# Griffin recurrent block with gated MLP, then layer-normed ReLU MLP

A Trainium2 kernel in raw Bass, and a series of changes to it. Each change is traced through the code, then its result is given.

The kernel walks 4096 tokens as eight chunks of 512, each with eight blocks of the hidden dimension, so 64 units run through `gate_up` and `down`, and most of them through `mlp_up` and `mlp_down`. PE does the products in eight PSUM banks, ACT evaluates the table functions and most high halves, the vector engine does most of the convolution, residual sums and layer-norm steps, the scans and the low halves, and Pool does the root-mean-square scales and several copies and sums. Weights and activations are kept as a high float32r part plus a low remainder, and `hi_split[n]` and `lo_split[n]` count the finished pieces of each weight. Chunks zero and one use unsplit weights for part of the mixing while the splits are still being made; on PE, ACT and the vector engine `first_period` covers the first eight units and `round_of` the rest. Order between engines, and between dependent instructions of ACT, the vector engine or Pool, comes from counted semaphore waits.

## The inputs

The reference program's inputs, by name, type and shape:

~~~text
L0_attn_x: float32 [4, 1024, 256]
L0_attn_norm1_w: float32 [256]
L0_attn_Wx: float32 [256, 256]
L0_attn_Wy: float32 [256, 256]
L0_attn_conv_w: float32 [4, 256]
L0_attn_conv_b: float32 [256]
L0_attn_Wi: float32 [256, 256]
L0_attn_Wa: float32 [256, 256]
L0_attn_lam: float32 [256]
L0_attn_Wo: float32 [256, 256]
L0_attn_norm2_w: float32 [256]
L0_attn_Wg: float32 [256, 1024]
L0_attn_Wu: float32 [256, 1024]
L0_attn_Wd: float32 [1024, 256]
L0_ffn_W1: float32 [256, 1024]
L0_ffn_b1: float32 [1024]
L0_ffn_W2: float32 [1024, 256]
L0_ffn_b2: float32 [256]
~~~

## The kernel

This version passes the check below. Parts that the changes do not touch are left out, as marked.

~~~python
from contextlib import ExitStack
import concourse.bass as bass
from concourse import mybir
FP32 = mybir.dt.float32
FP32R = mybir.dt.float32r
ACT = mybir.ActivationFunctionType
ALU = mybir.AluOpType
P = 128
T = 512
TT = T // P
TAPS = 4
LOOKBACK = TAPS - 1
RMS_EPS = 1e-6
LN_EPS = 1e-5
C_CONST = 8.0
GATE_FLOOR = 1e-12
SLOTS = 2
LAG_UP = 10
LAG_DOWN = 11
DMA = 16
def griffin_mlp_kernel(nc, x, norm1_w, Wx, Wy, conv_w, conv_b, Wi, Wa, lam, Wo, norm2_w, Wg, Wu, Wd,
                       W1, b1, W2, b2, out):
    B, S, D = x.shape
    H = Wg.shape[1]
    KD = D // P
    KH = H // P
    PAIRS = TT // 2
    CHUNKS = B * S // T
    UNITS = CHUNKS * KH
# ... lines 30 to 33 left out
    with ctx:
        def sb(name, shape, dt=FP32):
            return ctx.enter_context(nc.sbuf_tensor(name, shape, dt))
        def sem(name):
            return ctx.enter_context(nc.semaphore(name))
# ... lines 39 to 43 left out
        WIDTH = KD * H
        raw_of = {}
        with nc.sbuf_tensor("first_tT", [P, 2, KD, T], FP32) as raw:
            first_tT = [raw[:, c, :, :] for c in range(2)]
        with nc.sbuf_tensor("raw_2", [P, WIDTH], FP32) as raw:
# ... lines 49 to 53 left out
        with nc.sbuf_tensor("raw_xyai", [P, 4, KD * D], FP32) as raw:
# ... lines 55 to 62 left out
        with nc.sbuf_tensor("raw_o", [P, KD * D], FP32) as raw:
            raw_of["o"] = raw[:, :]
        h1.append(sb("h1_1", [P, TT, D]))
        with nc.sbuf_tensor("raw_1", [P, WIDTH], FP32) as raw:
# ... lines 67 to 74 left out
        with nc.sbuf_tensor("raw_gud", [P, 3, WIDTH], FP32) as raw:
# ... lines 76 to 83 left out
        VECS = {"n1": 0, "cb": 2, "lam": 4, "n2": 6, "cw": 8, "b1": 16}
        NV = 16 + KH
# ... lines 86 to 102 left out
        psum = [ctx.enter_context(nc.psum_tensor(f"psum{i}", [P, T], FP32)) for i in range(8)]
        GATE, UP, DOWN, SECOND, MIX = 0, 1, 2, 4, 6
        def vec(name, m):
            return vecs[:, VECS[name] + m:VECS[name] + m + 1]
        pieces = {"x": 2, "y": 2, "a": 1, "i": 1, "o": 1, "g": 2, "u": 2, "d": 2, "1": 2, "2": 2}
        def piece(ap, n, k):
            width = KD * dram[n].shape[1] * (dram[n].shape[0] // D) // pieces[n]
            return ap[:, k * width:(k + 1) * width]
        def flat(tensor):
            return tensor[:, :, :].rearrange("p k n -> p (k n)")
        def pair_of(tile, q):
            return tile[:, 2 * q:2 * q + 2, :].rearrange("p t d -> p (t d)")
# ... lines 115 to 118 left out
        def x_squares(c):
            return c + 2
# ... lines 121 to 128 left out
        LAST = CHUNKS - 1
        STEPS = 2 * KH
# ... lines 131 to 279 left out
        def _(pe):
# ... lines 281 to 325 left out
            def raw_product(bank, n, moving, done):
                for m in range(KD):
                    for k in range(KD):
                        last = raw_step(psum[bank + m][:, :], n, m, k, moving)
                    last.then_inc(done, 1)
            def first_x(c):
                pe.wait_ge(first_tT_ready, 4 + 2 * c)
                raw_product(MIX, "x", first_tT[c], wx_done)
# ... lines 334 to 340 left out
            def first_out(bank):
                for q in range(PAIRS):
                    for k in range(KD):
                        if q == 0:
                            pe.wait_ge(hy_ready, k + 1)
                        for tt in (2 * q, 2 * q + 1):
                            last = nc.tensor.matmul(half_bank(bank, tt), gy[:, k, toks(tt)], raw_weight("o")[:, k, :],
                                                    start=k == 0 and tt % 2 == 0, stop=k == KD - 1,
                                                    skip_group_check=True)
                    last.then_inc(wo_done, 1)
# ... lines 351 to 390 left out
            def gate_up(r):
                c, m = divmod(r, KH)
                if m == 0:
                    pe.wait_ge(uT_lo_ready, 2 * c + 2)
                if r == 1:
                    pe.wait_ge(h1_ready, 2)
                elif r >= 2:
                    pe.wait_ge(gelu_ready, r - 1 if r < KH - 1 else r)
                if r == 0:
                    split_done("g")
                product(gate_bank(r)[:, :], "g", m, uT_hi, uT_lo).then_inc(gate_done, 1)
                if r == 0:
                    split_done("u")
                if r >= 2:
                    pe.wait_ge(gu_ready, r - 1 if r < KH - 1 else r)
                if r > LAG_UP:
                    pe.wait_ge(hid_hi_ready, r - LAG_UP)
                product(up_bank(r)[:, :], "u", m, uT_hi, uT_lo).then_inc(up_done, 1)
            def down(r):
                c, m = divmod(r, KH)
                pe.wait_ge(gu_lo_ready, r + 1)
                if r == 0:
                    pe.wait_ge(gy_ready, 2 * KD)
                elif m == 0:
                    pe.wait_ge(s1_ready, 2 * c)
                for tt in range(TT):
                    last = product_by_tokens(half_bank(DOWN, tt), "d", m, gu_hi[:, r % SLOTS, toks(tt)],
                                             gu_lo[:, r % SLOTS, toks(tt)], m == 0 and tt % 2 == 0, m == KH - 1)
                last.then_inc(d_done, 1)
# ... lines 420 to 497 left out
            def mlp_down(w):
                c, m = divmod(w, KH)
                pe.wait_ge(hid_lo_ready, w + 1)
                if m == 0 and c >= 1:
                    pe.wait_ge(s2_ready, 2 * c)
                for tt in range(TT):
                    last = product_by_tokens(half_bank(SECOND, tt), "2", m, hid_hi[:, w % SLOTS, toks(tt)],
                                             hid_lo[:, w % SLOTS, toks(tt)], m == 0 and tt % 2 == 0, m == KH - 1)
                last.then_inc(e_done, 1)
            def units(r):
                return 0 <= r < UNITS
            def first_period(r):
                gate_up(r)
                if r in (1, 5):
                    pe.wait_ge(hi_split["d"], 1 + r // 5)
                    pe.wait_ge(lo_split["d"], 1 + r // 5)
                if 1 <= r < KH - 1:
                    down(r - 1)
                if r == 3:
                    split_done("a", "i")
                    mix_decay(1)
                    mix_input(1)
                if r == 6:
                    pe.wait_ge(t_ready, 12)
                    transposed(normed, tT_done, bank=SECOND)
                if r == KH - 1:
                    split_done("o")
                    mix_out(1)
                    down(r - 1)
                    down(r)
                    split_done("x")
                    mix_x(2, [0])
                    transposed_by_pairs(normed, 1, u_ready, uT_done, SECOND, (0, 0))
                    mix_x(2, [1])
            def round_of(r):
                p, m = divmod(r, KH)
                n = p + 1
                mixing = n < CHUNKS
                if units(r):
                    gate_up(r)
                if mixing and m == 0 and p >= 2:
                    transpose_t(n)
                if mixing and m == 3 and p >= 1:
                    mix_decay(n)
                if mixing and m == 7 and p >= 1:
                    transpose_u(n)
                if units(r - 1) and r != KH:
                    down(r - 1)
                if mixing and m == 3 and p >= 1:
                    mix_input(n)
                if r == KH + 4:
                    split_done("y")
                if r == LAG_UP:
                    split_done("1")
                if r == LAG_DOWN:
                    split_done("2")
                if units(r - LAG_UP):
                    mlp_up(r - LAG_UP)
                if units(r - LAG_DOWN):
                    mlp_down(r - LAG_DOWN)
                if mixing and m == 0 and p >= 2:
                    mix_x(n)
                if m == 1 and 1 <= p <= CHUNKS:
                    transpose_x1(p - 1)
                if mixing and m == 4 and p >= 1:
                    mix_y(n)
                if mixing and m == 5 and p >= 1:
                    mix_out(n)
            def keep_running(times, bank):
                for _ in range(times):
                    nc.tensor.matmul(psum[bank][:, 0:P], ident[:, :], ident[:, :], start=True, stop=True)
            pe.wait_ge(ident_ready, 1)
            keep_running(8, SECOND)
            pe.wait_ge(vecs_loaded, 6 * DMA)
            nc.tensor.transpose(psum[UP][:, 0:NV], vec_rows[:, :], ident[0:NV, 0:NV]).then_inc(vecs_transposed, 1)
            keep_running(1, SECOND)
            transposed_by_pairs(normed, 0, t_ready, tT_done, MIX, (2, 3))
            pe.wait_ge(w_loaded["x"], DMA)
            first_x(0)
            keep_running(7, SECOND)
            pe.wait_ge(vecs_ready, 1)
            pe.wait_ge(w_loaded["a"], DMA)
            first_decay(GATE)
            pe.wait_ge(w_loaded["i"], DMA)
            raw_product(SECOND, "i", xb, wi_done)
            pe.wait_ge(tap_done, 2)
            pe.wait_ge(t_ready, 8)
            transposed(normed, tT_done)
            pe.wait_ge(w_loaded["y"], DMA)
            raw_product(DOWN, "y", first_tT[0], wy_done)
            first_x(1)
            pe.wait_ge(w_loaded["o"], DMA)
            pe.wait_ge(tanh_i_ready, KD)
            first_out(SECOND)
            pe.wait_ge(gy_ready, KD)
            raw_product(DOWN, "y", first_tT[1], wy_done)
            transposed_by_pairs(normed, 0, u_ready, uT_done, GATE, (0, 5))
            for r in range(KH):
                first_period(r)
            for r in range(KH, UNITS):
                round_of(r)
            down(UNITS - 1)
            last_second()
        @block.scalar
        def _(act):
            def square_first_x():
                for q in range(PAIRS):
                    act.wait_ge(x0_loaded[q], DMA)
                    for tt in (2 * q, 2 * q + 1):
                        last = nc.scalar.activation(flat(decay)[:, tt * D:(tt + 1) * D], xs[0][:, tt, :], ACT.Square,
                                                    accum_out=ss1[:, tt:tt + 1])
                    last.then_inc(x_squared, 1)
            def square_x(c):
                act.wait_ge(x_loaded[c % 2], (c // 2 + c % 2) * DMA)
                act.wait_ge(rms1_ms, x_squares(c - 1))
                if c >= 2:
                    act.wait_ge(h_ready, 2 if c == 2 else 2 * c)
                for tt in range(TT):
                    last = nc.scalar.activation(flat(decay)[:, tt * D:(tt + 1) * D], xs[c % 2][:, tt, :], ACT.Square,
                                                accum_out=ss1[:, tt:tt + 1])
                last.then_inc(x_squared, 1)
            def third_norm_t():
                act.wait_ge(uT_done, 2)
                act.wait_ge(rms1_rstd, x_squares(2))
                for tt in range(TT):
# ... lines 623 to 628 left out
            def split_hi_by_pairs(dst, c, bank, done, ready):
                for q in range(PAIRS):
                    act.wait_ge(done, 2 * c + q + 1)
                    nc.scalar.activation(dst[:, :, half(q)], pair_bank(bank, q), ACT.Copy).then_inc(ready, 1)
            def conv_start(c, m):
                act.wait_ge(wx_done, 2 * c + m + 1)
                if c >= 1:
                    act.wait_ge(hy_ready, 2 * c)
                nc.scalar.activation(xv[:, m, LOOKBACK:LOOKBACK + T], psum[MIX + m][:, :],
                                     ACT.Copy).then_inc(xraw_ready, 1)
                nc.scalar.activation(xb[:, m, :], psum[MIX + m][:, :], ACT.Identity, bias=vec("cb", m),
                                     scale=vec("cw", LOOKBACK * KD + m)).then_inc(tap_done, 1)
            def xb_hi(c, ms=range(KD)):
                for m in ms:
                    act.wait_ge(taps_added, taps_done(c, LOOKBACK - 1, m))
                    nc.scalar.activation(mT_hi[:, m, :], xb[:, m, :], ACT.Copy).then_inc(xb_hi_ready, 1)
            def tanh_decay(c, bank=MIX):
                act.wait_ge(x_squared, x_squares(2 if c == 1 else max(c, 1)))
                for m in range(KD):
                    act.wait_ge(wa_done, 2 * c + m + 1)
                    nc.scalar.activation(decay[:, m, :], psum[bank + m][:, :], ACT.Tanh,
                                         scale=0.5).then_inc(tanh_a_ready, 1)
            def tanh_input(c, bank=MIX):
                if c >= 1:
# ... lines 653 to 657 left out
            def exp_decay(c):
                for m in range(KD):
                    act.wait_ge(tanh_a_ready, 2 * c + m + 1)
                    nc.scalar.activation(decay[:, m, :], decay[:, m, :], ACT.Exp, bias=half_c[:, m:m + 1],
                                         scale=half_c[:, m:m + 1]).then_inc(a_ready, 1)
# ... lines 663 to 676 left out
            def gelu_y(c, bank=MIX):
                if c == 1:
                    act.wait_ge(wo_done, PAIRS)
                elif c >= 2:
                    act.wait_ge(hy_lo_ready, 2 * (c - 1))
                for m in range(KD):
                    act.wait_ge(wy_done, 2 * c + m + 1)
                    nc.scalar.activation(gy[:, m, :], psum[bank + m][:, :],
                                         ACT.Gelu_apprx_tanh).then_inc(gy_ready, 1)
# ... lines 686 to 701 left out
            def first_norm_u(c):
                act.wait_ge(tT_done, 4 + 2 * c)
                for q in range(PAIRS):
                    act.wait_ge(rms2_rstd, 2 * c + q + 1)
                    for tt in (2 * q, 2 * q + 1):
                        nc.scalar.activation(normed[:, tt, :], h1[c][:, tt, :], ACT.Copy,
                                             scale=rstd2[:, tt:tt + 1]).then_inc(u_ready, 1)
            def gelu_gate(r):
                act.wait_ge(gate_done, r + 1)
# ... lines 711 to 714 left out
            def relu(w):
# ... lines 716 to 720 left out
                nc.scalar.activation(hid_raw[:, w % SLOTS, :], bank[:, :], ACT.Relu,
                                     bias=vec("b1", m)).then_inc(relu_ready, 1)
                if w >= SLOTS:
                    act.wait_ge(e_done, w - SLOTS + 1)
                nc.scalar.activation(hid_hi[:, w % SLOTS, :], bank[:, :], ACT.Relu,
                                     bias=vec("b1", m)).then_inc(hid_hi_ready, 1)
            def step_relu(i):
                act.wait_ge(step_w1_done, i + 1)
# ... lines 729 to 732 left out
                nc.scalar.activation(hid_raw[:, i % SLOTS, step_cols(i)], step_bank(i), ACT.Relu,
                                     bias=vec("b1", i % KH)).then_inc(step_relu_ready, 1)
                if i < 4:
                    act.wait_ge(e_done, UNITS - KH - 1 + i % SLOTS)
                else:
                    act.wait_ge(step_e_done, i - 3)
                nc.scalar.activation(hid_hi[:, i % SLOTS, step_cols(i)], step_bank(i), ACT.Relu,
                                     bias=vec("b1", i % KH)).then_inc(step_hi_ready, 1)
            def weight_hi(n, norm=None, ks=None):
                act.wait_ge(w_loaded[n], DMA)
                for k in range(pieces[n]) if ks is None else ks:
                    dst, src = piece(flat(w_hi[n]), n, k), piece(raw_of[n], n, k)
                    if norm:
                        ins = nc.scalar.activation(dst, src, ACT.Copy, scale=vec(norm, k))
                    else:
                        ins = nc.scalar.activation(dst, src, ACT.Copy)
                    ins.then_inc(hi_split[n], 1)
            def units(r):
                return 0 <= r < UNITS
            def first_period(r):
                n = 1
                gelu_gate(r)
                if r == 0:
                    weight_hi("a")
                    weight_hi("i")
                    weight_hi("1", ks=[0])
                if r == 1:
                    weight_hi("1", ks=[1])
                    weight_hi("o")
                    xb_hi(n, [0])
                    weight_hi("2", ks=[0])
                    xb_hi(n, [1])
                if r == 2:
                    weight_hi("x", "n1")
                    weight_hi("y", "n1")
                    weight_hi("d", ks=[1])
                if r == 3:
                    weight_hi("2", ks=[1])
                    square_x(2)
                    act.preload_act_table(ACT.Exp)
                    tanh_decay(n)
                    exp_decay(n)
                    tanh_input(n)
                    square_decay(n)
                    act.preload_act_table(ACT.Gelu_apprx_tanh)
                if r == 4:
                    gate_scale(n)
                    act.preload_act_table(ACT.Gelu_apprx_tanh)
                if r == 5:
                    third_norm_t()
                if r == 6:
                    hy_hi(n)
                if r == 7:
                    act.wait_ge(lo_split["2"], pieces["2"])
                    split_hi(tT_hi, tT_done, tT_hi_ready, 2, bank=SECOND)
                    square_first_h1(n)
                    first_norm_u(n)
                    split_hi_by_pairs(uT_hi, n, SECOND, uT_done, uT_hi_ready)
# ... lines 791 to 831 left out
            nc.scalar.activation(vecs[:, :], psum[UP][:, 0:NV], ACT.Copy).then_inc(vecs_ready, 1)
            act.wait_ge(vecs_ready, 1)
            nc.scalar.activation(sp[:, 0, :], vecs[:, VECS["lam"]:VECS["lam"] + KD], ACT.Abs).then_inc(lam_abs, 1)
            act.wait_ge(lam_abs, 1)
            nc.scalar.activation(sp[:, 1, :], sp[:, 0, :], ACT.Exp, scale=-1.0).then_inc(lam_exp, 1)
            act.wait_ge(tT_done, 1)
            for f in range(KD):
                nc.scalar.activation(first_tT[0][:, f, half(0)], pair_bank(MIX, 0)[:, f, :], ACT.Copy,
                                     scale=vec("n1", f)).then_inc(first_tT_ready, 1)
            conv_start(0, 0)
            conv_start(0, 1)
            square_x(1)
            weight_hi("g", "n2")
            tanh_decay(0, bank=GATE)
            act.wait_ge(consts_ready, 1)
            exp_decay(0)
            tanh_input(0, bank=SECOND)
            gate_scale(0)
            act.preload_act_table(ACT.Gelu_apprx_tanh)
            gelu_y(0, bank=DOWN)
            weight_hi("u", "n2")
            conv_start(1, 0)
            conv_start(1, 1)
            square_first_h1(0)
            first_norm_u(0)
            split_hi_by_pairs(uT_hi, 0, GATE, uT_done, uT_hi_ready)
            gelu_y(1, bank=DOWN)
            weight_hi("d", ks=[0])
            act.wait_ge(lo_split["g"], pieces["g"])
            for r in range(KH):
                first_period(r)
            for r in range(KH, UNITS):
                round_of(r)
            for w in (UNITS - KH - 2, UNITS - KH - 1):
                relu(w)
            for q in range(PAIRS):
                act.wait_ge(x1T_done, 2 * LAST + q + 1)
                nc.scalar.activation(x1T_hi[:, :, half(q)], pair_bank(MIX, q), ACT.Copy).then_inc(x1T_hi_ready, 1)
            for i in range(STEPS):
                step_relu(i)
        @block.vector
        def _(dve):
            def split_lo(dst, hi, hi_ready, ready, c, bank=MIX):
                for f in range(KD):
                    dve.wait_ge(hi_ready, 2 * c + f + 1)
                    nc.vector.tensor_tensor(dst[:, f, :], psum[bank + f][:, :], hi[:, f, :].bitcast(FP32),
                                            ALU.subtract).then_inc(ready, 1)
# ... lines 879 to 883 left out
            def first_norm_t():
                for q in range(PAIRS):
                    dve.wait_ge(rms1_rstd, q + 1)
                    for tt in (2 * q, 2 * q + 1):
                        nc.vector.tensor_scalar(normed[:, tt, :], xs[0][:, tt, :], rstd1[:, tt:tt + 1], None,
                                                ALU.mult).then_inc(t_ready, 1)
            def squared_decay():
                dve.wait_ge(xtail_saved, 1)
                for m in range(KD):
                    dve.wait_ge(a_ready, m + 1)
                    nc.vector.tensor_tensor(xv[:, m, 0:T], decay[:, m, :], decay[:, m, :],
                                            ALU.mult).then_inc(a_squared, 1)
                    room(0, [m])
            def convolve_half(c, step, m):
                tap = LOOKBACK - 1 - step
                if step == 0:
                    dve.wait_ge(xhead_ready, c + 1)
                    dve.wait_ge(xraw_ready, 2 * c + m + 1)
                    dve.wait_ge(tap_done, 2 * c + m + 1)
                else:
                    dve.wait_ge(taps_added, taps_done(c, step - 1, m))
                nc.vector.scalar_tensor_tensor(
                    xb[:, m, :], xv[:, m, tap:tap + T], vec("cw", tap * KD + m), xb[:, m, :],
                    ALU.mult, ALU.add).then_inc(taps_added, 1)
            def convolve(c, step):
                for m in range(KD):
                    convolve_half(c, step, m)
# ... lines 911 to 920 left out
            def gated_input(c, ms=range(KD)):
                for m in ms:
                    dve.wait_ge(tanh_i_ready, 2 * c + m + 1)
                    nc.vector.scalar_tensor_tensor(inp[:, m, :], inp[:, m, :], 1.0, xb[:, m, :], ALU.add,
                                                   ALU.mult).then_inc(ix_ready, 1)
            def scan_input(c, m):
                dve.wait_ge(gate_ready, 2 * c + m + 1)
# ... lines 928 to 937 left out
            def gated(c, ms=range(KD)):
                for m in ms:
                    dve.wait_ge(h_ready, 2 * c + m + 1)
                    nc.vector.tensor_copy(h_last[:, m:m + 1], xv[:, m, T - 1:T]).then_inc(h_saved, 1)
                    dve.wait_ge(gy_ready, 2 * c + m + 1)
                    nc.vector.tensor_tensor(gy[:, m, :], gy[:, m, :], xv[:, m, 0:T],
                                            ALU.mult).then_inc(hy_ready, 1)
# ... lines 945 to 949 left out
            def add_mix(c, q, bank=MIX):
                dve.wait_ge(wo_done, 2 * c + q + 1)
                nc.vector.tensor_tensor(pair_of(h1[c % 2], q), psum[bank + q][:, :], pair_of(xs[c % 2], q),
                                        ALU.add).then_inc(h1_ready, 1)
# ... lines 954 to 964 left out
            def normalise(c, i, q, ready):
                row = rows[c % 2]
                dve.wait_ge(ln_rstd_ready[i], 2 * c + q + 1)
                for tt in (2 * q, 2 * q + 1):
                    nc.vector.tensor_scalar(row[:, tt, :], row[:, tt, :], ln_mv[i][:, tt, 0:1],
                                            ln_rstd[i][:, tt:tt + 1], ALU.subtract, ALU.mult).then_inc(ready, 1)
# ... lines 971 to 978 left out
            def second_sum(c):
                dve.wait_ge(e_done, 8 * c + 8)
                dve.wait_ge(b2_added, 4 * c + 4)
                for q in range(PAIRS):
                    total = pair_of(rows[c % 2], q)
                    nc.vector.tensor_tensor(total, psum[SECOND + q][:, :], total,
                                            ALU.add).then_inc(s2_ready, 1)
# ... lines 986 to 1016 left out
            def weight_lo(n, norm=None, ks=None):
                for k in range(pieces[n]) if ks is None else ks:
                    dve.wait_ge(hi_split[n], k + 1)
                    dst, src = piece(flat(w_lo[n]), n, k), piece(raw_of[n], n, k)
                    hi = piece(flat(w_hi[n]), n, k).bitcast(FP32)
                    if norm:
                        ins = nc.vector.scalar_tensor_tensor(dst, src, vec(norm, k), hi, ALU.mult, ALU.subtract)
                    else:
                        ins = nc.vector.tensor_tensor(dst, src, hi, ALU.subtract)
                    ins.then_inc(lo_split[n], 1)
            def units(r):
                return 0 <= r < UNITS
            def scan_both(c):
                for k in range(KD):
                    scan_input(c, k)
                for k in range(KD):
                    scan(c, k)
# ... lines 1034 to 1073 left out
                    gated(n, [1])
                if r == 7:
                    add_mix(n, 1)
                    split_lo(tT_lo, tT_hi, tT_hi_ready, tT_lo_ready, 0, bank=SECOND)
                    first_sum(0)
                    statistics(0, 0, 0, s1_ready)
                    split_lo_by_pairs(uT_lo, uT_hi, 1, SECOND, uT_hi_ready, uT_lo_ready)
                    statistics(0, 0, 1, s1_ready)
            def round_of(r):
                p, m = divmod(r, KH)
                n, f, s = p + 1, p - 1, p - 2
                mixing, first, second = n < CHUNKS, 0 <= f < CHUNKS, 0 <= s < CHUNKS
                if r == KH or m == 1 and f >= 1 and first:
                    normalise(f, 0, 0, x1_ready)
                    normalise(f, 0, 1, x1_ready)
                if m == 2 and first:
                    split_lo(x1T_lo, x1T_hi, x1T_hi_ready, x1T_lo_ready, f)
                if m == 3 and second:
                    second_sum(s)
                if m == 4 and second:
                    normalise(s, 1, 0, out_ready)
                    normalise(s, 1, 1, out_ready)
                if m == 5 and mixing:
                    scan_both(n)
                if m == 6 and mixing:
                    for q in range(PAIRS):
                        add_mix(n, q)
                if units(r):
                    gate_times_up(r)
                if mixing:
                    if m == 0 and p >= 2:
                        split_lo(tT_lo, tT_hi, tT_hi_ready, tT_lo_ready, n - 2)
                    if r == KH:
                        convolve_half(n, 0, 0)
                    if r == KH + 1:
                        convolve_half(n, 1, 0)
                    if m == 1 and p >= 2:
                        convolve(n, 0)
                    if m == 2:
                        xb_lo(n)
                    if m == 4:
                        gated_input(n)
                    if m == 5:
                        gated(n)
                        hy_lo(n)
                    if m == 7:
                        split_lo(uT_lo, uT_hi, uT_hi_ready, uT_lo_ready, n)
                if m == 3 and second:
                    statistics(s, 1, 0, s2_ready)
                if units(r):
                    gate_lo(r)
                if mixing:
                    if r == KH:
                        convolve_half(n, 0, 1)
                    if r == KH + 1:
                        convolve_half(n, 1, 1)
                        convolve(n, 2)
                    if m == 1 and p >= 2:
                        convolve(n, 1)
                        convolve(n, 2)
                    if m == 4:
                        room(n)
                if m == 0 and f >= 1 and first:
                    first_sum(f)
                    statistics(f, 0, 0, s1_ready)
                    statistics(f, 0, 1, s1_ready)
                if m == 3 and second:
                    statistics(s, 1, 1, s2_ready)
                if units(r - LAG_UP):
                    hidden_lo(r - LAG_UP)
            steps = 0
            def lam_stepped(ins):
                nonlocal steps
                steps += 1
                ins.then_inc(lam_step, 1)
                dve.wait_ge(lam_step, steps)
# ... lines 1150 to 1152 left out
            for f in range(KD):
                nc.vector.tensor_scalar(first_tT[0][:, f, half(1)], pair_bank(MIX, 1)[:, f, :], vec("n1", f), None,
                                        ALU.mult).then_inc(first_tT_ready, 1)
            lams = vecs[:, VECS["lam"]:VECS["lam"] + KD]
            e, z, s, poly = (sp[:, i, :] for i in (1, 2, 3, 4))
# ... lines 1158 to 1162 left out
            lam_stepped(nc.vector.tensor_scalar(poly, z, 1.0 / 17.0, None, ALU.mult))
            for odd in range(15, 5, -2):
                lam_stepped(nc.vector.scalar_tensor_tensor(poly, poly, 1.0 / odd, z, ALU.add, ALU.mult))
            for m in range(KD):
                for step in range(LOOKBACK):
                    convolve_half(0, step, m)
            for odd in range(5, 1, -2):
                lam_stepped(nc.vector.scalar_tensor_tensor(poly, poly, 1.0 / odd, z, ALU.add, ALU.mult))
            lam_stepped(nc.vector.scalar_tensor_tensor(poly, poly, 1.0, s, ALU.add, ALU.mult))
            lam_stepped(nc.vector.tensor_scalar(z, lams, 0.0, -0.5 * C_CONST, ALU.max, ALU.mult))
            nc.vector.scalar_tensor_tensor(half_c[:, :], poly, -C_CONST, z, ALU.mult,
                                           ALU.add).then_inc(consts_ready, 1)
            weight_lo("g", "n2", ks=[0])
            squared_decay()
            gated_input(0, [0])
            dve.wait_ge(tT_done, 4)
            for f in range(KD):
                nc.vector.tensor_scalar(first_tT[1][:, f, :], psum[MIX + f][:, :], vec("n1", f), None,
                                        ALU.mult).then_inc(first_tT_ready, 1)
            gated_input(0, [1])
            scan_both(0)
            gated(0)
            weight_lo("g", "n2", ks=[1])
            add_mix(0, 0, bank=SECOND)
            convolve_half(1, 0, 0)
            add_mix(0, 1, bank=SECOND)
            dve.wait_ge(rms2_rstd, 1)
            convolve_half(1, 0, 1)
            dve.wait_ge(rms2_rstd, 2)
            weight_lo("u", "n2", ks=[0])
            split_lo_by_pairs(uT_lo, uT_hi, 0, GATE, uT_hi_ready, uT_lo_ready)
            weight_lo("u", "n2", ks=[1])
            weight_lo("d", ks=[0])
            for r in range(KH):
                first_period(r)
            for r in range(KH, UNITS):
                round_of(r)
            dve.wait_ge(d_done, UNITS)
            dve.wait_ge(xh_ready, 2 * CHUNKS)
            dve.wait_ge(out_stored[LAST % 2], LAST // 2 * PAIRS * DMA)
            for q in range(PAIRS):
                nc.vector.tensor_tensor(pair_of(rows[LAST % 2], q), psum[DOWN + q][:, :], pair_of(h1[LAST % 2], q),
                                        ALU.add).then_inc(s1_ready, 1)
                statistics(LAST, 0, q, s1_ready)
            hidden_lo(UNITS - KH - 2)
# ... lines 1208 to 1214 left out
            for i in range(STEPS):
# ... lines 1216 to 1222 left out
                if i == 10:
                    dve.wait_ge(step_e_done, KH)
                    dve.wait_ge(b2_added, TT * CHUNKS)
                    total = pair_of(rows[LAST % 2], 0)
                    nc.vector.tensor_tensor(total, psum[DOWN][:, :], total, ALU.add).then_inc(s2_ready, 1)
                if i == 11:
                    statistics(LAST, 1, 0, s2_ready)
# ... lines 1230 to 1236 left out
        def _(pool):
            def first_rms(c, ss, squared, ms_done, rstd, rstd_ready):
                for q in range(PAIRS):
                    tiles = slice(2 * q, 2 * q + 2)
                    pool.wait_ge(squared, 2 * c + q + 1)
                    nc.gpsimd.tensor_scalar(rstd[:, tiles], ss[:, tiles], 1.0 / D, RMS_EPS, ALU.mult,
                                            ALU.add).then_inc(ms_done, 1)
                    pool.wait_ge(ms_done, 2 * c + q + 1)
                    nc.gpsimd.tensor_tensor(rstd[:, tiles], rstd[:, tiles], minus_half[:, tiles],
                                            ALU.pow).then_inc(rstd_ready, 1)
            def rms(count, ss, squared, ms_done, rstd, rstd_ready):
                pool.wait_ge(squared, count)
                nc.gpsimd.tensor_scalar(rstd[:, :], ss[:, :], 1.0 / D, RMS_EPS, ALU.mult,
                                        ALU.add).then_inc(ms_done, 1)
                pool.wait_ge(ms_done, count)
                nc.gpsimd.tensor_tensor(rstd[:, :], rstd[:, :], minus_half[:, :], ALU.pow).then_inc(rstd_ready, 1)
            def norm_t(c):
                if c == 1:
                    pool.wait_ge(tT_done, 2)
                elif c >= 2:
                    pool.wait_ge(uT_done, 2 * c)
                pool.wait_ge(rms1_rstd, x_squares(c))
                for tt in range(TT):
                    nc.gpsimd.tensor_scalar(normed[:, tt, :], xs[c % 2][:, tt, :], rstd1[:, tt:tt + 1], 0.0,
                                            ALU.mult, ALU.add).then_inc(t_ready, 1)
            def head(c):
                if c >= 1:
                    pool.wait_ge(hy_ready, 2 * c)
                if c % 2 == 0:
                    nc.gpsimd.memset(xv[:, :, 0:LOOKBACK], 0.0).then_inc(xhead_ready, 1)
                else:
                    pool.wait_ge(xtail_saved, c)
                    nc.gpsimd.tensor_copy(xv[:, :, 0:LOOKBACK], xtail[:, :, :]).then_inc(xhead_ready, 1)
            def tail(c):
                pool.wait_ge(xhead_ready, c + 1)
                pool.wait_ge(xraw_ready, 2 * c + 2)
                nc.gpsimd.tensor_copy(xtail[:, :, :], xv[:, :, T:T + LOOKBACK]).then_inc(xtail_saved, 1)
            def norm_u(c):
                rms(h1_squares(c), ss2, h1_squared, rms2_ms, rstd2, rms2_rstd)
                pool.wait_ge(tT_done, 2 * c + 2)
                pool.wait_ge(rms2_rstd, h1_squares(c))
                for tt in range(TT):
                    nc.gpsimd.tensor_scalar(normed[:, tt, :], h1[c % 2][:, tt, :], rstd2[:, tt:tt + 1], 0.0,
                                            ALU.mult, ALU.add).then_inc(u_ready, 1)
            def add_x_h1(c):
                pool.wait_ge(u_ready, 4 * c + 4)
                for q in range(PAIRS):
                    total = pair_of(h1[c % 2], q)
                    nc.gpsimd.tensor_tensor(total, total, pair_of(xs[c % 2], q), ALU.add).then_inc(xh_ready, 1)
            def ln_scale(c, i, q):
                pool.wait_ge(mv_done[i], 2 * c + q + 1)
                pair_rstd = ln_rstd[i][:, 2 * q:2 * q + 2]
                nc.gpsimd.tensor_scalar(pair_rstd, ln_mv[i][:, 2 * q:2 * q + 2, 1], 1.0, LN_EPS, ALU.mult,
                                        ALU.add).then_inc(ve_done[i], 1)
                pool.wait_ge(ve_done[i], 2 * c + q + 1)
                nc.gpsimd.tensor_tensor(pair_rstd, pair_rstd, minus_half[:, 0:2],
                                        ALU.pow).then_inc(ln_rstd_ready[i], 1)
            def add_b2(c):
                row = rows[c % 2]
                pool.wait_ge(x1T_done, 2 * c + 2)
                for tt in range(TT):
                    nc.gpsimd.tensor_tensor(row[:, tt, :], row[:, tt, :], b2_rows[:, :],
                                            ALU.add).then_inc(b2_added, 1)
            def gate_hi(r):
                pool.wait_ge(gu_ready, r + 1)
                if r >= SLOTS:
                    pool.wait_ge(d_done, r - SLOTS + 1)
                nc.gpsimd.tensor_scalar(gu_hi[:, r % SLOTS, :], gu_raw[:, r % SLOTS, :], 1.0, 0.0, ALU.mult,
                                        ALU.add).then_inc(gu_hi_ready, 1)
            def round_of(r):
                p, m = divmod(r, KH)
                n, f, s = p + 1, p - 1, p - 2
                mixing, first, second = n < CHUNKS, 0 <= f < CHUNKS, 0 <= s < CHUNKS
                if p == 0:
                    gate_hi(r)
                    if r == 3:
                        rms(x_squares(2), ss1, x_squared, rms1_ms, rstd1, rms1_rstd)
                    if r == 7:
                        first_rms(n, ss2, h1_squared, rms2_ms, rstd2, rms2_rstd)
                        add_x_h1(n)
                    return
                if r == KH:
                    for q in range(PAIRS):
                        ln_scale(0, 0, q)
                if mixing:
                    if m == 0:
                        head(n)
                    if m == 1:
                        tail(n)
                if r < UNITS:
                    gate_hi(r)
                if m == 0 and f >= 1 and first:
                    for q in range(PAIRS):
                        ln_scale(f, 0, q)
                if m == 3 and second:
                    for q in range(PAIRS):
                        ln_scale(s, 1, q)
                if m == 3 and first:
                    add_b2(f)
                if mixing:
                    if m == 6:
                        norm_u(n)
                        if n + 1 < CHUNKS:
                            rms(x_squares(n + 1), ss1, x_squared, rms1_ms, rstd1, rms1_rstd)
                    if m == 7:
                        if n + 1 < CHUNKS:
                            norm_t(n + 1)
                        add_x_h1(n)
            nc.gpsimd.memset(ident[:, :], 0.0).then_inc(ident_zero, 1)
            nc.gpsimd.memset(minus_half[:, :], -0.5)
            pool.wait_ge(ident_zero, 1)
            nc.gpsimd.affine_select(out=ident[:, :], in_=ident[:, :], compare_op=ALU.not_equal, fill=1.0,
                                    base=0, pattern=[[-1, P]], channel_multiplier=1).then_inc(ident_ready, 1)
            head(0)
            first_rms(0, ss1, x_squared, rms1_ms, rstd1, rms1_rstd)
            pool.wait_ge(t_ready, 4)
            rms(x_squares(1), ss1, x_squared, rms1_ms, rstd1, rms1_rstd)
            norm_t(1)
            tail(0)
            head(1)
            first_rms(0, ss2, h1_squared, rms2_ms, rstd2, rms2_rstd)
            add_x_h1(0)
            tail(1)
            pool.wait_ge(b2_loaded, DMA)
            for r in range(UNITS):
                round_of(r)
            for q in range(PAIRS):
                ln_scale(LAST, 0, q)
            add_b2(LAST)
            for q in range(PAIRS):
                ln_scale(LAST - 1, 1, q)
            ln_scale(LAST, 1, 0)
            for tt in (2, 3):
                pool.wait_ge(mv_done[1], 2 * LAST + tt)
                tile_rstd = ln_rstd[1][:, tt:tt + 1]
                nc.gpsimd.tensor_scalar(tile_rstd, ln_mv[1][:, tt:tt + 1, 1], 1.0, LN_EPS, ALU.mult,
                                        ALU.add).then_inc(ve_done[1], 1)
                pool.wait_ge(ve_done[1], 2 * LAST + tt)
                nc.gpsimd.tensor_tensor(tile_rstd, tile_rstd, minus_half[:, 0:1],
                                        ALU.pow).then_inc(ln_rstd_ready[1], 1)
_INS = ["L0_attn_x", "L0_attn_norm1_w", "L0_attn_Wx", "L0_attn_Wy", "L0_attn_conv_w", "L0_attn_conv_b",
        "L0_attn_Wi", "L0_attn_Wa", "L0_attn_lam", "L0_attn_Wo", "L0_attn_norm2_w", "L0_attn_Wg",
        "L0_attn_Wu", "L0_attn_Wd", "L0_ffn_W1", "L0_ffn_b1", "L0_ffn_W2", "L0_ffn_b2"]
_OUTS = [((4, 1024, 256), "float32")]
def kernel(**inputs):
# ... lines 1382 to 1387 left out
    for name in _INS:
        a = _np.ascontiguousarray(inputs[name])
        arrays[f"in_{name}_dram"] = a
        args.append(nc.dram_tensor(f"in_{name}_dram", a.shape, _mybir.dt.from_np(a.dtype), kind="ExternalInput").ap())
    for i, (shape, dtype) in enumerate(_OUTS):
        dt = _mybir.dt.from_np(_np.dtype(dtype))
        args.append(nc.dram_tensor(f"out_{i}_dram", shape, dt, kind="ExternalOutput").ap())
# ... lines 1395 to 1399 left out
~~~

## The check

Each version is built for the chip and then run in the instruction-level simulator with its race detector on. The run must end, and the outputs must be finite and agree with the reference within bounds. A version can fail by a data race (a PSUM bank conflict among them), a semaphore race, a deadlock, NaN or inf, wrong values, a read of memory that it has not written, or a refusal by the build. The simulator fills memory that was never written with NaN and refuses most reads of bytes that still belong to an earlier tile.

## Change 1, to the kernel above

~~~diff
--- before.py
+++ after.py
@@ -508,9 +508,11 @@
                 return 0 <= r < UNITS
             def first_period(r):
                 gate_up(r)
-                if r in (1, 5):
-                    pe.wait_ge(hi_split["d"], 1 + r // 5)
-                    pe.wait_ge(lo_split["d"], 1 + r // 5)
+                if r == 1:
+                    pe.wait_ge(hi_split["d"], pieces["d"])
+                    pe.wait_ge(lo_split["d"], 1)
+                if r == 5:
+                    pe.wait_ge(lo_split["d"], pieces["d"])
                 if 1 <= r < KH - 1:
                     down(r - 1)
                 if r == 3:
~~~

PE's `first_period` now waits at `r == 1` for both pieces of `hi_split["d"]` and one of `lo_split["d"]`, and at `r == 5` for both of `lo_split["d"]`. Two things are to be checked: whether `hi_split["d"]` can reach `pieces["d"]` without work PE issues after its `r == 1` wait, and whether every `down` reads only pieces of `w_lo["d"]` that the `lo_split["d"]` waits cover.

`hi_split["d"]` receives two increments, both from ACT: `weight_hi("d", ks=[0])` just before the first period, and `weight_hi("d", ks=[1])` under `if r == 2:` in ACT's `first_period`. The second call stands behind `gelu_gate(2)`, which opens with `act.wait_ge(gate_done, r + 1)`, a wait for 3. `gate_done` rises once per PE `gate_up`, and PE meets its new wait right after `gate_up(1)`, with two raised.

So at `r == 1` PE needs `hi_split["d"]` at 2 while it stands at 1. The missing increment is behind ACT's wait for a third `gate_done`. That third one comes from `gate_up(2)`, behind PE's wait. Each engine issues its own stream in order, so neither can step over its wait.

For the low half, `pieces["d"]` is 2 over eight blocks, four blocks a piece. `down(0)` to `down(3)` run at `r` 1 to 4 under `lo_split["d"]` 1, and `down(4)` runs at `r == 5` under 2. That cover is right, but PE never leaves `r == 1`.

Verdict: it deadlocks.

Result: the version deadlocked.

~~~text
DeadlockException: Deadlock detected!
simulate(): machine quiescent with 5 timeline(s) still parked — deadlock:
  Core 0: ACT waits for PE, PE waits for ACT.
  Core 0: ACT is stuck at I-4260 (EventSemaphore, just before kernel.py:715): gate_done (Sem189) is 2 and must be >= 3. PE I-280 (Matmult, kernel.py:285) would add 1, but comes 19 instructions after I-260, where PE is stuck; 61 more instructions would add to it.
  Core 0: PE is stuck at I-260 (EventSemaphore, just before kernel.py:291): w_d_hi_split (Sem119) is 1 and must be >= 2. ACT I-4269 (Activation, kernel.py:750) would add 1, but comes 6 instructions after I-4260, where ACT is stuck.
[cut]
~~~

## Change 2, to the kernel above

~~~diff
--- before.py
+++ after.py
@@ -1172,7 +1172,6 @@
             lam_stepped(nc.vector.tensor_scalar(z, lams, 0.0, -0.5 * C_CONST, ALU.max, ALU.mult))
             nc.vector.scalar_tensor_tensor(half_c[:, :], poly, -C_CONST, z, ALU.mult,
                                            ALU.add).then_inc(consts_ready, 1)
-            weight_lo("g", "n2", ks=[0])
             squared_decay()
             gated_input(0, [0])
             dve.wait_ge(tT_done, 4)
@@ -1182,13 +1181,11 @@
             gated_input(0, [1])
             scan_both(0)
             gated(0)
-            weight_lo("g", "n2", ks=[1])
             add_mix(0, 0, bank=SECOND)
             convolve_half(1, 0, 0)
             add_mix(0, 1, bank=SECOND)
-            dve.wait_ge(rms2_rstd, 1)
             convolve_half(1, 0, 1)
-            dve.wait_ge(rms2_rstd, 2)
+            weight_lo("g", "n2")
             weight_lo("u", "n2", ks=[0])
             split_lo_by_pairs(uT_lo, uT_hi, 0, GATE, uT_hi_ready, uT_lo_ready)
             weight_lo("u", "n2", ks=[1])
~~~

The vector engine now runs both pieces of `weight_lo("g", "n2")` after `convolve_half(1, 0, 1)`, and its two waits on `rms2_rstd` are removed. Two things are to be checked: whether every buffer the vector engine touches after the removed `rms2_rstd` waits is ordered by other semaphores, and whether `lo_split["g"]` reaches `pieces["g"]` without depending on work that ACT or PE holds behind it.

The removed waits ask for `rms2_rstd` 1 and 2, Pool's counts for `rstd2`. For these counts the reader of `rstd2` outside Pool is ACT's `first_norm_u`, under its own `act.wait_ge(rms2_rstd, 2 * c + q + 1)`. `convolve_half(1, 0, 1)` updates `xb[:, 1, :]` from `xv` after `xhead_ready` 2, `xraw_ready` 4 and `tap_done` 4. Each `weight_lo` piece waits for `hi_split[n]` at `k + 1` and is written once. PE reads `w_lo["g"]` in `gate_up(0)`, behind `uT_lo_ready` 2, which `split_lo_by_pairs` raises after those writes. Every buffer keeps an order.

ACT asks for `lo_split["g"]` 2 only after `gelu_y(1, bank=DOWN)`, and PE only inside `gate_up(0)`. Ahead of the two increments the vector engine needs `wo_done` 1 and 2 from `first_out`, and `tap_done` 4 from `conv_start(1, 1)`. That call needs `wx_done` 4 from `first_x(1)` and `hy_ready` 2 from `gated(0)`, which is earlier in the vector stream. `head(1)` supplies `xhead_ready` after `hy_ready` 2 and `xtail_saved` 1. `hi_split["g"]` 2 comes from ACT before `tanh_decay(0, bank=GATE)`. All suppliers precede both waits, so the count arrives.

Verdict: it passes the check.

Result: the version passed the check.

## Change 3, on top of change 2

This one passes the check and is taken as given; some later changes start from it.

~~~diff
--- before.py
+++ after.py
@@ -508,9 +508,11 @@
                 return 0 <= r < UNITS
             def first_period(r):
                 gate_up(r)
-                if r in (1, 5):
-                    pe.wait_ge(hi_split["d"], 1 + r // 5)
-                    pe.wait_ge(lo_split["d"], 1 + r // 5)
+                if r == 1:
+                    pe.wait_ge(hi_split["d"], pieces["d"])
+                    pe.wait_ge(lo_split["d"], 1)
+                if r == 5:
+                    pe.wait_ge(lo_split["d"], pieces["d"])
                 if 1 <= r < KH - 1:
                     down(r - 1)
                 if r == 3:
@@ -586,12 +588,14 @@
             pe.wait_ge(w_loaded["y"], DMA)
             raw_product(DOWN, "y", first_tT[0], wy_done)
             first_x(1)
+            pe.wait_ge(tanh_a_ready, KD)
+            keep_running(4, GATE)
             pe.wait_ge(w_loaded["o"], DMA)
             pe.wait_ge(tanh_i_ready, KD)
             first_out(SECOND)
             pe.wait_ge(gy_ready, KD)
             raw_product(DOWN, "y", first_tT[1], wy_done)
-            transposed_by_pairs(normed, 0, u_ready, uT_done, GATE, (0, 5))
+            transposed_by_pairs(normed, 0, u_ready, uT_done, GATE, (3, 5))
             for r in range(KH):
                 first_period(r)
             for r in range(KH, UNITS):
@@ -765,11 +769,9 @@
                 if r == 2:
                     weight_hi("x", "n1")
                     weight_hi("y", "n1")
-                    weight_hi("d", ks=[1])
                 if r == 3:
                     weight_hi("2", ks=[1])
                     square_x(2)
-                    act.preload_act_table(ACT.Exp)
                     tanh_decay(n)
                     exp_decay(n)
                     tanh_input(n)
@@ -841,7 +843,7 @@
             conv_start(0, 0)
             conv_start(0, 1)
             square_x(1)
-            weight_hi("g", "n2")
+            weight_hi("g", "n2", ks=[0])
             tanh_decay(0, bank=GATE)
             act.wait_ge(consts_ready, 1)
             exp_decay(0)
@@ -849,14 +851,15 @@
             gate_scale(0)
             act.preload_act_table(ACT.Gelu_apprx_tanh)
             gelu_y(0, bank=DOWN)
-            weight_hi("u", "n2")
+            weight_hi("g", "n2", ks=[1])
+            weight_hi("u", "n2", ks=[0])
             conv_start(1, 0)
             conv_start(1, 1)
             square_first_h1(0)
+            weight_hi("u", "n2", ks=[1])
             first_norm_u(0)
             split_hi_by_pairs(uT_hi, 0, GATE, uT_done, uT_hi_ready)
             gelu_y(1, bank=DOWN)
-            weight_hi("d", ks=[0])
             act.wait_ge(lo_split["g"], pieces["g"])
             for r in range(KH):
                 first_period(r)
@@ -1083,11 +1086,13 @@
                 p, m = divmod(r, KH)
                 n, f, s = p + 1, p - 1, p - 2
                 mixing, first, second = n < CHUNKS, 0 <= f < CHUNKS, 0 <= s < CHUNKS
-                if r == KH or m == 1 and f >= 1 and first:
+                if m == 1 and first:
                     normalise(f, 0, 0, x1_ready)
                     normalise(f, 0, 1, x1_ready)
                 if m == 2 and first:
                     split_lo(x1T_lo, x1T_hi, x1T_hi_ready, x1T_lo_ready, f)
+                if m == 2 and p == 1:
+                    convolve(n, 2)
                 if m == 3 and second:
                     second_sum(s)
                 if m == 4 and second:
@@ -1103,11 +1108,7 @@
                 if mixing:
                     if m == 0 and p >= 2:
                         split_lo(tT_lo, tT_hi, tT_hi_ready, tT_lo_ready, n - 2)
-                    if r == KH:
-                        convolve_half(n, 0, 0)
-                    if r == KH + 1:
-                        convolve_half(n, 1, 0)
-                    if m == 1 and p >= 2:
+                    if m == 1:
                         convolve(n, 0)
                     if m == 2:
                         xb_lo(n)
@@ -1123,14 +1124,10 @@
                 if units(r):
                     gate_lo(r)
                 if mixing:
-                    if r == KH:
-                        convolve_half(n, 0, 1)
-                    if r == KH + 1:
-                        convolve_half(n, 1, 1)
-                        convolve(n, 2)
-                    if m == 1 and p >= 2:
+                    if m == 1:
                         convolve(n, 1)
-                        convolve(n, 2)
+                        if p > 1:
+                            convolve(n, 2)
                     if m == 4:
                         room(n)
                 if m == 0 and f >= 1 and first:
@@ -1300,6 +1297,12 @@
                     pool.wait_ge(d_done, r - SLOTS + 1)
                 nc.gpsimd.tensor_scalar(gu_hi[:, r % SLOTS, :], gu_raw[:, r % SLOTS, :], 1.0, 0.0, ALU.mult,
                                         ALU.add).then_inc(gu_hi_ready, 1)
+            def weight_hi(n, norm=None, ks=None):
+                pool.wait_ge(w_loaded[n], DMA)
+                for k in range(pieces[n]) if ks is None else ks:
+                    nc.gpsimd.tensor_scalar(piece(flat(w_hi[n]), n, k), piece(raw_of[n], n, k),
+                                            vec(norm, k) if norm else 1.0, 0.0,
+                                            ALU.mult, ALU.add).then_inc(hi_split[n], 1)
             def round_of(r):
                 p, m = divmod(r, KH)
                 n, f, s = p + 1, p - 1, p - 2
@@ -1312,9 +1315,6 @@
                         first_rms(n, ss2, h1_squared, rms2_ms, rstd2, rms2_rstd)
                         add_x_h1(n)
                     return
-                if r == KH:
-                    for q in range(PAIRS):
-                        ln_scale(0, 0, q)
                 if mixing:
                     if m == 0:
                         head(n)
@@ -1322,7 +1322,7 @@
                         tail(n)
                 if r < UNITS:
                     gate_hi(r)
-                if m == 0 and f >= 1 and first:
+                if m == 0 and first:
                     for q in range(PAIRS):
                         ln_scale(f, 0, q)
                 if m == 3 and second:
@@ -1352,9 +1352,11 @@
             tail(0)
             head(1)
             first_rms(0, ss2, h1_squared, rms2_ms, rstd2, rms2_rstd)
-            add_x_h1(0)
+            weight_hi("d")
             tail(1)
             pool.wait_ge(b2_loaded, DMA)
+            add_x_h1(0)
+            pool.wait_ge(lo_split["u"], pieces["u"])
             for r in range(UNITS):
                 round_of(r)
             for q in range(PAIRS):
~~~

## Change 4, to the kernel above

~~~diff
--- before.py
+++ after.py
@@ -856,7 +856,6 @@
             first_norm_u(0)
             split_hi_by_pairs(uT_hi, 0, GATE, uT_done, uT_hi_ready)
             gelu_y(1, bank=DOWN)
-            weight_hi("d", ks=[0])
             act.wait_ge(lo_split["g"], pieces["g"])
             for r in range(KH):
                 first_period(r)
@@ -1083,11 +1082,13 @@
                 p, m = divmod(r, KH)
                 n, f, s = p + 1, p - 1, p - 2
                 mixing, first, second = n < CHUNKS, 0 <= f < CHUNKS, 0 <= s < CHUNKS
-                if r == KH or m == 1 and f >= 1 and first:
+                if m == 1 and first:
                     normalise(f, 0, 0, x1_ready)
                     normalise(f, 0, 1, x1_ready)
                 if m == 2 and first:
                     split_lo(x1T_lo, x1T_hi, x1T_hi_ready, x1T_lo_ready, f)
+                if m == 2 and p == 1:
+                    convolve(n, 2)
                 if m == 3 and second:
                     second_sum(s)
                 if m == 4 and second:
~~~

ACT's `weight_hi("d", ks=[0])` before the first period is removed, `normalise(f, 0, q)` runs only at `m == 1`, and `convolve(n, 2)` is added at `m == 2` of period one. Two things are to be checked: whether `hi_split["d"]` reaches each count that the vector engine and PE await, and whether each half of `xb` receives every tap of chunk two exactly once.

After the removal, the one remaining supplier of `hi_split["d"]` is ACT's `weight_hi("d", ks=[1])` at `r == 2`, a single increment. The vector engine's `weight_lo("d", ks=[0])`, its last line before the first period, waits for 1. ACT reaches `r == 2` only through `xb_hi(n, [0])` at `r == 1`, which waits on `taps_added` for step `LOOKBACK - 1` of chunk one. Ahead of `weight_lo("d", ks=[0])` the vector stream issues eight half-taps: six for chunk zero, then `convolve_half(1, 0, 0)` and `convolve_half(1, 0, 1)`, both step 0.

The circle closes there. The vector engine waits for `hi_split["d"]` 1 with the count at 0; ACT would raise it but waits for chunk one's third tap; that tap lies behind the vector engine's wait. PE also asks for 1 at `r == 1`.

At the second place chunk two already runs `convolve(n, 2)` at `r == KH + 1`, so the added call at `m == 2` applies the last tap twice to each half. That fault lies in period one, which the vector engine never enters.

Verdict: it deadlocks.

Result: the version deadlocked.

~~~text
DeadlockException: Deadlock detected!
simulate(): machine quiescent with 11 timeline(s) still parked — deadlock:
  Core 0: ACT waits for DVE, DVE waits for ACT.
  Core 0: ACT is stuck at I-4253 (Activation, kernel.py:644): taps_added (Sem159) is 8 and must be >= 11. DVE I-5435 (TensorScalarPtr, kernel.py:904) would add 1, but comes 3 instructions after I-5430, where DVE is stuck; 41 more instructions would add to it.
  Core 0: DVE is stuck at I-5430 (TensorTensor, kernel.py:1024): w_d_hi_split (Sem119) is 0 and must be >= 1. ACT I-4268 (Activation, kernel.py:748) would add 1, but comes 9 instructions after I-4253, where ACT is stuck.
[cut]
~~~

## Change 5, on top of change 3

~~~diff
--- before.py
+++ after.py
@@ -860,6 +860,7 @@
             first_norm_u(0)
             split_hi_by_pairs(uT_hi, 0, GATE, uT_done, uT_hi_ready)
             gelu_y(1, bank=DOWN)
+            weight_hi("d", ks=[0])
             act.wait_ge(lo_split["g"], pieces["g"])
             for r in range(KH):
                 first_period(r)
@@ -1086,13 +1087,11 @@
                 p, m = divmod(r, KH)
                 n, f, s = p + 1, p - 1, p - 2
                 mixing, first, second = n < CHUNKS, 0 <= f < CHUNKS, 0 <= s < CHUNKS
-                if m == 1 and first:
+                if r == KH or m == 1 and f >= 1 and first:
                     normalise(f, 0, 0, x1_ready)
                     normalise(f, 0, 1, x1_ready)
                 if m == 2 and first:
                     split_lo(x1T_lo, x1T_hi, x1T_hi_ready, x1T_lo_ready, f)
-                if m == 2 and p == 1:
-                    convolve(n, 2)
                 if m == 3 and second:
                     second_sum(s)
                 if m == 4 and second:
~~~

ACT regains `weight_hi("d", ks=[0])` beside Pool's, the vector engine's first `normalise` returns to `r == KH`, and `convolve(n, 2)` at `m == 2` of period one is removed. Two things are to be checked: whether Pool's `ln_scale(0, 0, q)` can run before the vector engine's `gate_times_up(KH)`, and whether `taps_added` reaches the counts that `xb_hi` awaits for chunk two.

In the version it starts from, Pool runs `ln_scale(0, 0, q)` after `gate_hi(8)`, which needs `gu_ready` 9 from `gate_times_up(8)`. `normalise(0, 0, q)` now opens the vector engine's round 8, ahead of that call, and waits for `ln_rstd_ready[0]`. That is a closed circle. At the second place chunk two gets steps 0 and 1 at `r` 9, and `if p > 1:` withholds step 2, so four of six half-taps arrive and `xb_hi` is left short. Both faults lie in period one.

An earlier one stands before the first period. Piece 0 of `w_hi["d"]` now has two writers, Pool's `weight_hi("d")` and ACT's `weight_hi("d", ks=[0])`, each waiting only for `w_loaded["d"]`. ACT's last tie to Pool is `rms2_rstd` 2 in `first_norm_u(0)`, raised by the Pool instruction just before Pool's write. The later `uT_done`, `wo_done` and `wy_done` come from PE work that needs no further Pool step.

The two writes are therefore unordered, and this race is met first. Two increments for piece 0 also let `hi_split["d"]` reach 2 with piece 1 unwritten.

Verdict: it fails with a data race.

Result: the version failed with a data race.

~~~text
RaceCondition: Single-core race (core 0)
WRITE(w_d_hi) without proper synchronization with prior op WRITE(w_d_hi) which is Pool instruction #26, but this WRITE is only synchronized with Pool instructions through #25.
Prior Instruction I-6848 :  PL TensorScalarPtr wait:S[w_d_loaded]>=16 out=[dt.float32r@w_d_hi_set:[[2048, 128], [1, 1024]]] in=[dt.float32@raw_gud_set+4096:[[6144, 128], [1, 1024]], 1, 0] op0=AluOpType.mult reverse0=False op1=AluOpType.add reverse1=False apply_transpose=False is_tensor_scalar_addr=False is_scalar_tensor_tensor=False is_tensor_tensor_scan=False negate_second_output=False  update:S[w_d_hi_split]++1
[cut]
~~~

## Change 6, on top of change 3

~~~diff
--- before.py
+++ after.py
@@ -508,11 +508,9 @@
                 return 0 <= r < UNITS
             def first_period(r):
                 gate_up(r)
-                if r == 1:
-                    pe.wait_ge(hi_split["d"], pieces["d"])
-                    pe.wait_ge(lo_split["d"], 1)
-                if r == 5:
-                    pe.wait_ge(lo_split["d"], pieces["d"])
+                if r in (1, 5):
+                    pe.wait_ge(hi_split["d"], 1 + r // 5)
+                    pe.wait_ge(lo_split["d"], 1 + r // 5)
                 if 1 <= r < KH - 1:
                     down(r - 1)
                 if r == 3:
@@ -588,8 +586,6 @@
             pe.wait_ge(w_loaded["y"], DMA)
             raw_product(DOWN, "y", first_tT[0], wy_done)
             first_x(1)
-            pe.wait_ge(tanh_a_ready, KD)
-            keep_running(4, GATE)
             pe.wait_ge(w_loaded["o"], DMA)
             pe.wait_ge(tanh_i_ready, KD)
             first_out(SECOND)
~~~

PE's waits on `hi_split["d"]` and `lo_split["d"]` return to one piece at `r == 1` and two at `r == 5`, and the `tanh_a_ready` wait with `keep_running(4, GATE)` is removed. Two things are to be checked: whether each `down` reads only pieces of `w_hi["d"]` those waits cover, and whether PE's next write to `psum[GATE]` follows ACT's reads in `tanh_decay(0, bank=GATE)`.

`pieces["d"]` is 2 over eight blocks of `w_hi["d"]`, so piece 0 holds blocks 0 to 3. Pool's `weight_hi("d")` writes piece 0, then piece 1, one increment each. The Trainium skill ("GPSIMD Engine Reference") states that a Pool instruction completes when all eight cores are done, and each core takes instructions in order, so a count of 1 means piece 0 is complete. PE waits for 1 at `r == 1`, ahead of `down(0)` to `down(3)` at `r` 1 to 4. At `r == 5` the expression `1 + r // 5` is 2, ahead of `down(4)`. The same counts on `lo_split["d"]` cover the low half.

ACT's `tanh_decay(0, bank=GATE)` reads `psum[GATE]` and `psum[GATE + 1]`, raising `tanh_a_ready` to 2. `exp_decay(0)` waits for those two counts, and `gelu_y(0, bank=DOWN)` comes later in ACT's stream and raises `gy_ready`. PE's next write to `psum[GATE]` is `transposed_by_pairs(normed, 0, u_ready, uT_done, GATE, (3, 5))`, behind `pe.wait_ge(gy_ready, KD)`. The reads are finished before it without the removed wait.

Verdict: it passes the check.

Result: the version passed the check.

## Change 7, on top of change 2

~~~diff
--- before.py
+++ after.py
@@ -856,7 +856,6 @@
             first_norm_u(0)
             split_hi_by_pairs(uT_hi, 0, GATE, uT_done, uT_hi_ready)
             gelu_y(1, bank=DOWN)
-            weight_hi("d", ks=[0])
             act.wait_ge(lo_split["g"], pieces["g"])
             for r in range(KH):
                 first_period(r)
@@ -1083,11 +1082,13 @@
                 p, m = divmod(r, KH)
                 n, f, s = p + 1, p - 1, p - 2
                 mixing, first, second = n < CHUNKS, 0 <= f < CHUNKS, 0 <= s < CHUNKS
-                if r == KH or m == 1 and f >= 1 and first:
+                if m == 1 and first:
                     normalise(f, 0, 0, x1_ready)
                     normalise(f, 0, 1, x1_ready)
                 if m == 2 and first:
                     split_lo(x1T_lo, x1T_hi, x1T_hi_ready, x1T_lo_ready, f)
+                if m == 2 and p == 1:
+                    convolve(n, 2)
                 if m == 3 and second:
                     second_sum(s)
                 if m == 4 and second:
@@ -1172,6 +1173,7 @@
             lam_stepped(nc.vector.tensor_scalar(z, lams, 0.0, -0.5 * C_CONST, ALU.max, ALU.mult))
             nc.vector.scalar_tensor_tensor(half_c[:, :], poly, -C_CONST, z, ALU.mult,
                                            ALU.add).then_inc(consts_ready, 1)
+            weight_lo("g", "n2", ks=[0])
             squared_decay()
             gated_input(0, [0])
             dve.wait_ge(tT_done, 4)
@@ -1181,6 +1183,7 @@
             gated_input(0, [1])
             scan_both(0)
             gated(0)
+            weight_lo("g", "n2", ks=[1])
             add_mix(0, 0, bank=SECOND)
             convolve_half(1, 0, 0)
             add_mix(0, 1, bank=SECOND)
@@ -1300,6 +1303,12 @@
                     pool.wait_ge(d_done, r - SLOTS + 1)
                 nc.gpsimd.tensor_scalar(gu_hi[:, r % SLOTS, :], gu_raw[:, r % SLOTS, :], 1.0, 0.0, ALU.mult,
                                         ALU.add).then_inc(gu_hi_ready, 1)
+            def weight_hi(n, norm=None, ks=None):
+                pool.wait_ge(w_loaded[n], DMA)
+                for k in range(pieces[n]) if ks is None else ks:
+                    nc.gpsimd.tensor_scalar(piece(flat(w_hi[n]), n, k), piece(raw_of[n], n, k),
+                                            vec(norm, k) if norm else 1.0, 0.0,
+                                            ALU.mult, ALU.add).then_inc(hi_split[n], 1)
             def round_of(r):
                 p, m = divmod(r, KH)
                 n, f, s = p + 1, p - 1, p - 2
~~~

ACT's early `weight_hi("d", ks=[0])` is removed, Pool gains a `weight_hi` definition, two `weight_lo("g", ...)` calls are added, `normalise` moves to `m == 1`, and `convolve(n, 2)` is added at `m == 2`. Two things are to be checked: whether chunk two's last tap is added to `xb` exactly once, and whether some engine raises `hi_split["d"]` before the vector engine's `weight_lo("d", ks=[0])` needs it.

Chunk two already takes `convolve(n, 2)` at `r == KH + 1`, and the new call at `m == 2` repeats it, so `xb` receives its last tap twice. For the second place, Pool's `weight_hi` is defined and never called. ACT's one remaining `d` call is at `r == 2`, behind `xb_hi(n, [0])`, whose tap the vector engine issues after `weight_lo("d", ks=[0])`. That closes a circle. Both faults lie further along the vector stream than what follows.

Piece 1 of `w_lo["g"]` is written right after `gated(0)` and again in `weight_lo("g", "n2")` after `convolve_half(1, 0, 1)`. The waits between them, on `wo_done`, `xhead_ready`, `xraw_ready` and `tap_done`, trace back to `hy_ready` 2. That count is raised by the last instruction of `gated(0)`, one ahead of the first write. `hi_split["g"]` 2 is ACT's.

Nothing orders the two writes of piece 1, and the second precedes `weight_lo("d", ks=[0])`, so this race is met first. Both store the same values, so this pair alone would not harm a chip; it breaks the race detector's rule.

Verdict: it fails with a data race.

Result: the version failed with a data race.

~~~text
RaceCondition: Single-core race (core 0)
WRITE(w_g_lo) without proper synchronization with prior op WRITE(w_g_lo) which is DVE instruction #45, but this WRITE is only synchronized with DVE instructions through #44.
Prior Instruction I-5406 : DVE TensorScalarPtr wait:S[w_g_hi_split]>=2 out=[dt.float32r@w_g_lo_set+1024:[[2048, 128], [1, 1024]]] in=[dt.float32@raw_gud_set+1024:[[6144, 128], [1, 1024]], dt.float32@vecs_set+7:[[24, 128], [1, 1]], dt.float32@w_g_hi_set+1024:[[2048, 128], [1, 1024]]] op0=AluOpType.mult reverse0=False op1=AluOpType.subtract reverse1=False apply_transpose=False is_tensor_scalar_addr=False is_scalar_tensor_tensor=True is_tensor_tensor_scan=False negate_second_output=False  update:S[w_g_lo_split]++1
[cut]
~~~
